# A change to a kernel

A Trainium2 kernel in raw Bass. Each change is traced through the code before it is run; then its result is given, and at the end why.

## The inputs

From the reference program:

~~~python
kernel_name = 'mk_cond_resid_d4_seqx_r4_c06ce8'
~~~

The reference program's inputs, by name, type and shape:

~~~text
x: float32 [32, 256, 256]
cond_1024: float32 [32, 256]
L0_cond_W_z: float32 [256, 256]
L0_cond_U_z: float32 [256, 256]
L0_cond_C_z: float32 [256, 256]
L0_cond_b_z: float32 [256]
L0_cond_W_r: float32 [256, 256]
L0_cond_U_r: float32 [256, 256]
L0_cond_C_r: float32 [256, 256]
L0_cond_b_r: float32 [256]
L0_cond_W: float32 [256, 256]
L0_cond_U: float32 [256, 256]
L0_cond_C: float32 [256, 256]
L0_cond_b: float32 [256]
L1_cond_W: float32 [256, 512]
L1_cond_b: float32 [256]
L1_cond_alpha: float32 [256]
L2_cond_W_f: float32 [256, 256]
L2_cond_b_f: float32 [256]
L2_cond_W_i: float32 [256, 256]
L2_cond_b_i: float32 [256]
L2_cond_W_h: float32 [256, 256]
L2_cond_b_h: float32 [256]
L3_cond_base_up: float32 [256, 256]
L3_cond_base_down: float32 [256, 256]
L3_cond_ln_gamma: float32 [256]
L3_cond_ln_beta: float32 [256]
L3_cond_W1: float32 [256, 256]
L3_cond_bias1: float32 [256]
L3_cond_W2: float32 [256, 8192]
L3_cond_bias2: float32 [8192]
~~~

## The kernel

This version passes the check below.

~~~python
import concourse.bass as bass
from concourse import mybir
from contextlib import ExitStack
B, T, D, R = 32, 256, 256, 8
P = 128
HALVES, SLABS, BLK = 2, 4, 32
SLAB = D // SLABS
SLOT = 4
BODY = 2 * SLOT
T_PAD = T + BODY
GB = 4
GROUPS = B // GB
COLS = 2 * T
EPS, LN_EPS = 1e-8, 1e-5
def build_program(nc, io):
    fp32, bf16 = mybir.dt.float32, mybir.dt.bfloat16
    ALU, ACT = mybir.AluOpType, mybir.ActivationFunctionType
    ctx = ExitStack()
    with ctx:
        def sb(name, shape, dt=fp32):
            return ctx.enter_context(nc.sbuf_tensor(name, shape, dt))
        def pb(name, shape):
            return ctx.enter_context(nc.psum_tensor(name, shape, fp32))
        def sem(name):
            return ctx.enter_context(nc.semaphore(name))
        wx = sb("wx", [P, HALVES, SLABS, 3, SLAB])
        cx = sb("cx", [P, HALVES, SLABS, 3, SLAB])
        urz = sb("urz", [P, HALVES, SLABS, 2, SLAB])
        uh = sb("uh", [P, HALVES, SLABS, SLAB])
        wz1 = sb("wz1", [P, HALVES, SLABS, SLAB])
        wh1 = sb("wh1", [P, HALVES, SLABS, SLAB])
        bias_rows = sb("bias_rows", [P, 4, SLAB])
        cond_f = sb("cond_f", [P, HALVES, B])
        leak = sb("leak", [P, HALVES, B])
        const_row = sb("const_row", [P, 4, SLAB])
        rest1 = sb("rest1", [P, 4, SLAB])
        rest2 = sb("rest2", [P, 4, SLAB])
        const_parts = [sb(f"const_part{n}", [P, 4, SLAB], bf16) for n in range(3)]
        ident = sb("ident", [P, P], bf16)
        x_in = sb("x_in", [P, 2, SLOT, HALVES, B])
        rz = sb("rz", [P, 2, 2, SLAB])
        cand = sb("cand", [P, 2, SLAB])
        h = sb("h", [P, 2, SLAB])
        h_f = sb("h_f", [P, 2, HALVES, B])
        x1_f = sb("x1_f", [P, 2, HALVES, B])
        rh = sb("rh", [P, 2, SLAB])
        rh_f = sb("rh_f", [P, 2, HALVES, B])
        zh = sb("zh", [P, 2, SLAB])
        kept = sb("kept", [P, 2, SLAB])
        moved = sb("moved", [P, 2, SLAB])
        gate = sb("gate", [P, 2, SLAB])
        gate_f = sb("gate_f", [P, 2, HALVES, B])
        gx = sb("gx", [P, 2, HALVES, B])
        leaked = sb("leaked", [P, 2, HALVES, B])
        pre1 = sb("pre1", [P, 2, HALVES, B])
        h1_f = sb("h1_f", [P, 2, HALVES, B])
        x2 = sb("x2", [P, HALVES, B, T])
        wl2 = sb("wl2", [P, HALVES, 3, HALVES, P])
        bl2 = sb("bl2", [P, 3, HALVES])
        wdown = sb("wdown", [P, HALVES, HALVES, P])
        wup = sb("wup", [P, HALVES, HALVES, P])
        w1 = sb("w1", [P, HALVES, HALVES, P])
        bias1 = sb("bias1", [P, HALVES])
        w2 = sb("w2", [P, 2048])
        bias2_f = sb("bias2_f", [P, 2, R, HALVES])
        bias2_b = sb("bias2_b", [P, 2, 512])
        cond_rows = sb("cond_rows", [P, D])
        cond_slab = sb("cond_slab", [P, SLAB])
        gamma = sb("gamma", [P, SLAB])
        beta = sb("beta", [P, SLAB])
        stats = sb("stats", [P, 6])
        mean_var = sb("mean_var", [P, 2])
        var_eps = sb("var_eps", [P, 1])
        std = sb("std", [P, 1])
        rstd = sb("rstd", [P, 1])
        normed = sb("normed", [P, SLAB])
        scaled = sb("scaled", [P, SLAB])
        ada = sb("ada", [P, SLAB])
        ada_f = sb("ada_f", [P, HALVES, B])
        hid_f = sb("hid_f", [P, HALVES, B])
        rank_in = sb("rank_in", [P, 2, HALVES, B, R])
        rank_b = sb("rank_b", [P, 2, 512])
        rank_out = sb("rank_out", [P, 2, GROUPS, D])
        f_t = sb("f_t", [P, 2, COLS])
        i_t = sb("i_t", [P, 2, COLS])
        c_t = sb("c_t", [P, 2, COLS])
        s_t = sb("s_t", [P, COLS])
        rec = sb("rec", [P, 2, COLS])
        fn = sb("fn", [P, COLS])
        fe = sb("fe", [P, COLS])
        ic = sb("ic", [P, 2, COLS])
        ni = sb("ni", [P, 2, COLS])
        wrev = sb("wrev", [P, COLS])
        wn = urz[:].rearrange("p a b c e -> p (a b c e)")[:, 0:2 * COLS].rearrange("p (k c) -> p k c", k=2)
        csum = cx[:].rearrange("p a b c e -> p (a b c e)")[:, 0:2 * COLS].rearrange("p (k c) -> p k c", k=2)
        dec = sb("dec", [P, COLS])
        hid2 = wx[:].rearrange("p a b c e -> p (a b c e)")[:, 0:2 * COLS].rearrange("p (k c) -> p k c", k=2)
        cond_g = sb("cond_g", [P, HALVES, GB])
        x3 = sb("x3", [P, HALVES, GB, T])
        rin_g = sb("rin_g", [P, 2, HALVES, GB, BLK])
        rout_g = sb("rout_g", [P, 2, D])
        u_s = sb("u_s", [P, T])
        v_s = sb("v_s", [P, T])
        mid = w2[:].rearrange("p (q h t) -> p q h t", q=GB, h=HALVES)
        y = sb("y", [P, 2, HALVES, T])
        banks = [pb(f"bank{n}", [P, 512]) for n in range(8)]
        pre_a = banks[0:2]
        pre_g = banks[2:4]
        weights_in = sem("weights_in")
        tail_in = sem("tail_in")
        w2_in = [sem("w2_in0"), sem("w2_in1")]
        ident_zero, ident_done = sem("ident_zero"), sem("ident_done")
        x_loaded = [sem("x_loaded0"), sem("x_loaded1")]
        const_pre, const_row_done, part_done, rest_done = (
            sem("const_pre"), sem("const_row_done"), sem("part_done"), sem("rest_done"))
        first_pre, first_rz, first_cand, first_h, first_hf = (
            sem("first_pre"), sem("first_rz"), sem("first_cand"), sem("first_h"), sem("first_hf"))
        leak_done = sem("leak_done")
        rz_pre, cand_pre, gate_pre = sem("rz_pre"), sem("cand_pre"), sem("gate_pre")
        rz_done, cand_done, gate_done, h1_done = sem("rz_done"), sem("cand_done"), sem("gate_done"), sem("h1_done")
        rh_done, rhf_done, zh_done, kept_done = sem("rh_done"), sem("rhf_done"), sem("zh_done"), sem("kept_done")
        gatef_done, gx_done, pre1_done = sem("gatef_done"), sem("gx_done"), sem("pre1_done")
        moved_done, h_done, hf_done, x1_done = sem("moved_done"), sem("h_done"), sem("hf_done"), sem("x1_done")
        leaked_done, x2_done = sem("leaked_done"), sem("x2_done")
        ln_step, std_done, ada_done, hid_pre, hid_done = (
            sem("ln_step"), sem("std_done"), sem("ada_done"), sem("hid_pre"), sem("hid_done"))
        w2_used, rin_pre, rin_done, rb_pre, rb_done = (
            sem("w2_used"), sem("rin_pre"), sem("rin_done"), sem("rb_pre"), sem("rb_done"))
        scratch_out, rout_in = sem("scratch_out"), sem("rout_in")
        pad_done = sem("pad_done")
        l2_pre, f_done, i_done, c_done = sem("l2_pre"), sem("f_done"), sem("i_done"), sem("c_done")
        s_done, rec_done, fn_done, fe_done, ic_done, ni_done = (
            sem("s_done"), sem("rec_done"), sem("fn_done"), sem("fe_done"), sem("ic_done"), sem("ni_done"))
        wrev_done, wn_done, csum_done, dec_done, hid2_done, x3_done = (
            sem("wrev_done"), sem("wn_done"), sem("csum_done"), sem("dec_done"), sem("hid2_done"), sem("x3_done"))
        stage_done = sem("stage_done")
        u_pre, u_done, mid_pre, mid_done, v_pre, v_done, out_pre, y_done = (
            sem("u_pre"), sem("u_done"), sem("mid_pre"), sem("mid_done"), sem("v_pre"), sem("v_done"),
            sem("out_pre"), sem("y_done"))
        y_stored = [sem("y_stored0"), sem("y_stored1")]
        WEIGHT_LOADS = [(wx, "wx"), (cx, "cx"), (bias_rows, "bias_rows"), (cond_f, "cond_f"), (urz, "urz"),
                        (uh, "uh"), (wz1, "wz1"), (wh1, "wh1"), (leak, "alpha")]
        TAIL_LOADS = [(cond_rows, "cond_rows"), (cond_slab, "cond_slab"), (gamma, "gamma"), (beta, "beta"),
                      (w1, "w1"), (bias1, "bias1"), (bias2_f, "bias2_f"), (bias2_b, "bias2_b"),
                      (wl2, "wl2"), (bl2, "bl2"), (wdown, "wdown"), (wup, "wup")]
        W2_PIECES = 8
        STAGED = 5
        scratch = io["scratch"]
        block = ctx.enter_context(nc.Block())
        @block.sync
        def _(sp):
            for dst, name in WEIGHT_LOADS:
                sp.dma_start(dst[:], io[name]).then_inc(weights_in, 16)
            for s in range(2):
                sp.dma_start(x_in[:, s], io["x"][:, s * SLOT:(s + 1) * SLOT]).then_inc(x_loaded[s], 16)
            for dst, name in TAIL_LOADS:
                sp.dma_start(dst[:], io[name]).then_inc(tail_in, 16)
            with sp.Fori(0, T // BODY) as n:
                for s in range(2):
                    sp.wait_ge(x1_done, n * BODY + (s + 1) * SLOT)
                    sp.dma_start(x_in[:, s], io["x"][:, bass.ds(n * BODY + BODY + s * SLOT, SLOT)]
                                 ).then_inc(x_loaded[s], 16)
            for k in range(W2_PIECES):
                if k >= 2:
                    sp.wait_ge(w2_used, k - 1)
                half = (k % 2) * 1024
                sp.dma_start(w2[:, half:half + 1024].rearrange("p (h n) -> p h n", h=HALVES),
                             io["w2"][:, :, k * 512:(k + 1) * 512]).then_inc(w2_in[k % 2], 16)
            for k in range(W2_PIECES):
                sp.wait_ge(w2_used, W2_PIECES + k - 1)
                half = (k % 2) * 1024
                sp.dma_start(w2[:, half:half + 1024].rearrange("p (h n) -> p h n", h=HALVES),
                             io["w2"][:, :, 4096 + k * 512:4096 + (k + 1) * 512]
                             ).then_inc(w2_in[k % 2], 16)
            sp.wait_ge(rb_done, 2)
            for q in range(SLABS):
                for w in range(2):
                    sp.dma_start(scratch[w, :, 2 * q:2 * q + 2, :].rearrange("b r d -> b (r d)"),
                                 rank_b[32 * q:32 * q + 32, w, :]).then_inc(scratch_out, 16)
            sp.wait_ge(scratch_out, 16 * 2 * SLABS)
            sp.wait_ge(pad_done, 2)
            for q in range(GB):
                for w in range(2):
                    sp.dma_start(rank_out[32 * q:32 * q + R, w],
                                 scratch[w].rearrange("(g q) r d -> q r g d", q=GB)[q]).then_inc(rout_in, 16)
            sp.sem_inc(y_stored[0], 1)
            sp.sem_inc(y_stored[1], 1)
            with sp.Fori(0, GROUPS) as g:
                for q in range(GB):
                    sp.wait_ge(y_done, g * GB + q + 2)
                    sp.dma_start(io["out"][:, :, bass.ds(g * GB + q, 1), :].rearrange("p h o t -> p h (o t)"),
                                 y[:, q % 2]).then_inc(y_stored[q % 2], 16)
            for s in range(2):
                sp.wait_ge(y_stored[s], 16 * B // 2 + 1)
        @block.gpsimd
        def _(pool):
            pool.memset(ident[:], 0.0).then_inc(ident_zero, 1)
            pool.wait_ge(ident_zero, 1)
            pool.affine_select(out=ident[:], in_=ident[:], compare_op=ALU.not_equal, fill=1.0, base=0,
                               pattern=[[-1, P]], channel_multiplier=1).then_inc(ident_done, 1)
            pool.memset(rin_g[:], 0.0).then_inc(pad_done, 1)
            pool.memset(rank_out[:], 0.0).then_inc(pad_done, 1)
            pool.sem_inc(x2_done, 1)
            pool.sem_inc(y_done, 1)
            pool.wait_ge(leak_done, 1)
            pool.tensor_tensor(leaked[:, 0], leak[:], cond_f[:], ALU.mult).then_inc(leaked_done, 1)
            with pool.Fori(0, T // BODY) as n:
                for u in range(BODY):
                    t = n * BODY + u
                    pool.wait_ge(h1_done, t + 2)
                    pool.tensor_tensor(leaked[:, (u + 1) % 2], leak[:], h1_f[:, u % 2],
                                       ALU.mult).then_inc(leaked_done, 1)
                    pool.tensor_tensor(x2[:, :, :, t], x1_f[:, u % 2], h1_f[:, u % 2],
                                       ALU.add).then_inc(x2_done, 1)
            pool.wait_ge(pad_done, 2)
            pool.wait_ge(rin_done, 4)
            pool.wait_ge(rout_in, 16 * 2 * GB)
            with pool.Fori(0, GROUPS) as g:
                pool.wait_ge(y_done, g * GB + 1)
                for w in range(2):
                    pool.tensor_copy(rin_g[:, w, :, :, 0:R], rank_in[:, w, :, bass.ds(g * GB, GB), :]
                                     ).then_inc(stage_done, 1)
                    pool.tensor_copy(rout_g[:, w, :], rank_out[:, w, bass.ds(g, 1), :]
                                     .rearrange("p o d -> p (o d)")).then_inc(stage_done, 1)
                pool.tensor_copy(cond_g[:], cond_f[:, :, bass.ds(g * GB, GB)]).then_inc(stage_done, 1)
                for unit in range(4):
                    k, c = unit % 2, g * 4 + unit
                    pool.wait_ge(c_done, c + 1)
                    pool.tensor_tensor(ic[:, k], i_t[:, k], c_t[:, k], ALU.mult).then_inc(ic_done, 1)
                    pool.wait_ge(rec_done, c + 1)
                    pool.wait_ge(ic_done, c + 1)
                    pool.tensor_tensor(ni[:, k], ic[:, k], rec[:, k], ALU.mult).then_inc(ni_done, 1)
        @block.scalar
        def _(act):
            act.wait_ge(first_pre, 1)
            act.activation(rz[:, 0].rearrange("p a e -> p (a e)"), pre_a[0][:, 0:128],
                           ACT.Sigmoid).then_inc(first_rz, 1)
            act.activation(cand[:, 0], pre_a[0][:, 128:192], ACT.Tanh).then_inc(first_cand, 1)
            with act.Fori(0, T // BODY) as n:
                for u in range(BODY):
                    t, now, nxt = n * BODY + u, u % 2, (u + 1) % 2
                    act.wait_ge(rz_pre, t + 1)
                    act.activation(rz[:, nxt].rearrange("p a e -> p (a e)"), pre_a[nxt][:, 0:128],
                                   ACT.Sigmoid).then_inc(rz_done, 1)
                    act.wait_ge(gate_pre, t + 1)
                    act.activation(gate[:, now], pre_g[now][:, 0:SLAB], ACT.Sigmoid).then_inc(gate_done, 1)
                    act.wait_ge(cand_pre, t + 1)
                    act.activation(cand[:, nxt], pre_a[nxt][:, 128:192], ACT.Tanh).then_inc(cand_done, 1)
                    act.wait_ge(pre1_done, t + 1)
                    act.activation(h1_f[:, now], pre1[:, now], ACT.Tanh).then_inc(h1_done, 1)
            act.wait_ge(ln_step, 3)
            act.activation(std[:], var_eps[:], ACT.Sqrt).then_inc(std_done, 1)
            act.wait_ge(hid_pre, 1)
            for m in range(HALVES):
                act.activation(hid_f[:, m], banks[4][:, m * B:(m + 1) * B], ACT.Gelu,
                               bias=bias1[:, m:m + 1]).then_inc(hid_done, 1)
            with act.Fori(0, GROUPS) as g:
                for unit in range(4):
                    k, c = unit % 2, g * 4 + unit
                    m = unit % 2
                    for mat, (dst, fun, done) in enumerate(
                            ((f_t, ACT.Sigmoid, f_done), (i_t, ACT.Sigmoid, i_done), (c_t, ACT.Identity, c_done))):
                        act.wait_ge(l2_pre, g * 12 + unit * 3 + mat + 1)
                        if mat == 0 and unit >= 2:
                            act.wait_ge(wn_done, c - 1)
                        act.activation(dst[:, k], banks[(unit * 3 + mat) % 4][:], fun,
                                       bias=bl2[:, mat, m:m + 1]).then_inc(done, 1)
                act.wait_ge(u_pre, g + 1)
                act.activation(u_s[:], banks[4][:, 0:T], ACT.Copy).then_inc(u_done, 1)
                for q in range(GB):
                    act.wait_ge(mid_pre, g * GB + q + 1)
                    act.activation(mid[:, q].rearrange("p h t -> p (h t)"), banks[5 + q % 3][:],
                                   ACT.Gelu).then_inc(mid_done, 1)
                act.wait_ge(v_pre, g + 1)
                act.activation(v_s[:], banks[4][:, 0:T], ACT.Copy).then_inc(v_done, 1)
        @block.vector
        def _(dve):
            dve.wait_ge(weights_in, 16 * len(WEIGHT_LOADS))
            dve.tensor_scalar(leak[:], leak[:], -1.0, 1.0, ALU.mult, ALU.add).then_inc(leak_done, 1)
            dve.tensor_copy(h1_f[:, 1], cond_f[:]).then_inc(h1_done, 1)
            dve.wait_ge(const_pre, 1)
            dve.tensor_tensor(const_row[:, 0:3].rearrange("p a e -> p (a e)"), pre_a[0][:, 0:192],
                              bias_rows[:, 0:3].rearrange("p a e -> p (a e)"), ALU.add).then_inc(const_row_done, 1)
            dve.tensor_copy(const_row[:, 3], bias_rows[:, 3]).then_inc(const_row_done, 1)
            dve.wait_ge(const_row_done, 2)
            dve.tensor_copy(const_parts[0][:], const_row[:]).then_inc(part_done, 1)
            dve.wait_ge(part_done, 1)
            dve.tensor_tensor(rest1[:], const_row[:], const_parts[0][:], ALU.subtract).then_inc(rest_done, 1)
            dve.wait_ge(rest_done, 1)
            dve.tensor_copy(const_parts[1][:], rest1[:]).then_inc(part_done, 1)
            dve.wait_ge(part_done, 2)
            dve.tensor_tensor(rest2[:], rest1[:], const_parts[1][:], ALU.subtract).then_inc(rest_done, 1)
            dve.wait_ge(rest_done, 2)
            dve.tensor_copy(const_parts[2][:], rest2[:]).then_inc(part_done, 1)
            dve.wait_ge(first_cand, 1)
            dve.tensor_tensor(h[:, 0], rz[:, 0, 1], cand[:, 0], ALU.mult).then_inc(h_done, 1)
            dve.wait_ge(h_done, 1)
            dve.transpose(h_f[:, 0].rearrange("p h b -> p (h b)"), h[:, 0]).then_inc(hf_done, 1)
            dve.wait_ge(x_loaded[0], 16)
            dve.wait_ge(hf_done, 1)
            dve.tensor_tensor(x1_f[:, 0], x_in[:, 0, 0], h_f[:, 0], ALU.add).then_inc(x1_done, 1)
            with dve.Fori(0, T // BODY) as n:
                for u in range(BODY):
                    t, now, nxt = n * BODY + u, u % 2, (u + 1) % 2
                    slot, at = ((u + 1) // SLOT) % 2, (u + 1) % SLOT
                    dve.wait_ge(rz_done, t + 1)
                    dve.tensor_tensor(rh[:, nxt], rz[:, nxt, 0], h[:, now], ALU.mult).then_inc(rh_done, 1)
                    dve.tensor_tensor(zh[:, nxt], rz[:, nxt, 1], h[:, now], ALU.mult).then_inc(zh_done, 1)
                    dve.wait_ge(rh_done, t + 1)
                    dve.transpose(rh_f[:, nxt].rearrange("p h b -> p (h b)"), rh[:, nxt]).then_inc(rhf_done, 1)
                    dve.wait_ge(zh_done, t + 1)
                    dve.tensor_tensor(kept[:, nxt], h[:, now], zh[:, nxt], ALU.subtract).then_inc(kept_done, 1)
                    dve.wait_ge(gate_done, t + 1)
                    dve.transpose(gate_f[:, now].rearrange("p h b -> p (h b)"), gate[:, now]).then_inc(gatef_done, 1)
                    dve.wait_ge(gatef_done, t + 1)
                    dve.tensor_tensor(gx[:, now], gate_f[:, now], x1_f[:, now], ALU.mult).then_inc(gx_done, 1)
                    dve.wait_ge(cand_done, t + 1)
                    dve.tensor_tensor(moved[:, nxt], rz[:, nxt, 1], cand[:, nxt], ALU.mult).then_inc(moved_done, 1)
                    dve.wait_ge(gx_done, t + 1)
                    dve.wait_ge(leaked_done, t + 1)
                    dve.tensor_tensor(pre1[:, now], gx[:, now], leaked[:, now], ALU.add).then_inc(pre1_done, 1)
                    dve.wait_ge(moved_done, t + 1)
                    dve.wait_ge(kept_done, t + 1)
                    dve.tensor_tensor(h[:, nxt], kept[:, nxt], moved[:, nxt], ALU.add).then_inc(h_done, 1)
                    dve.wait_ge(h_done, t + 2)
                    dve.transpose(h_f[:, nxt].rearrange("p h b -> p (h b)"), h[:, nxt]).then_inc(hf_done, 1)
                    if at == 0:
                        dve.wait_ge(x_loaded[slot], (n + 1 + (1 if slot == 0 else 0)) * 16)
                    dve.wait_ge(x2_done, t + 1)
                    dve.wait_ge(hf_done, t + 2)
                    dve.tensor_tensor(x1_f[:, nxt], x_in[:, slot, at], h_f[:, nxt], ALU.add).then_inc(x1_done, 1)
            dve.wait_ge(tail_in, 16 * len(TAIL_LOADS))
            dve.bn_stats(stats[:], cond_rows[:]).then_inc(ln_step, 1)
            dve.wait_ge(ln_step, 1)
            dve.bn_aggr(mean_var[:], stats[:]).then_inc(ln_step, 1)
            dve.wait_ge(ln_step, 2)
            dve.tensor_scalar(var_eps[:], mean_var[:, 1:2], LN_EPS, None, ALU.add).then_inc(ln_step, 1)
            dve.wait_ge(std_done, 1)
            dve.reciprocal(rstd[:], std[:]).then_inc(ln_step, 1)
            dve.wait_ge(ln_step, 4)
            dve.tensor_scalar(normed[:], cond_slab[:], mean_var[:, 0:1], rstd[:, 0:1],
                              ALU.subtract, ALU.mult).then_inc(ln_step, 1)
            dve.wait_ge(ln_step, 5)
            dve.tensor_tensor(scaled[:], normed[:], gamma[:], ALU.mult).then_inc(ln_step, 1)
            dve.wait_ge(ln_step, 6)
            dve.tensor_tensor(ada[:], scaled[:], beta[:], ALU.add).then_inc(ln_step, 1)
            dve.wait_ge(ln_step, 7)
            dve.transpose(ada_f[:].rearrange("p h b -> p (h b)"), ada[:]).then_inc(ada_done, 1)
            dve.wait_ge(rin_pre, 1)
            for w in range(2):
                for m in range(HALVES):
                    src = banks[w][:].rearrange("p (r m b) -> p m b r", r=R, m=HALVES)[:, m]
                    bias = bias2_f[:, w, :, m].rearrange("p (o r) -> p o r", o=1).broadcast_to([P, B, R])
                    dve.tensor_tensor(rank_in[:, w, m], src, bias, ALU.add).then_inc(rin_done, 1)
            dve.wait_ge(rb_pre, 1)
            for w in range(2):
                dve.tensor_tensor(rank_b[:, w], banks[2 + w][:], bias2_b[:, w], ALU.add).then_inc(rb_done, 1)
            with dve.Fori(0, GROUPS) as g:
                for unit in range(4):
                    k, c, m, hf = unit % 2, g * 4 + unit, unit % 2, unit // 2
                    dve.wait_ge(i_done, c + 1)
                    dve.scalar_tensor_tensor(s_t[:], f_t[:, k], EPS, i_t[:, k],
                                             ALU.add, ALU.add).then_inc(s_done, 1)
                    dve.wait_ge(s_done, c + 1)
                    dve.reciprocal(rec[:, k], s_t[:]).then_inc(rec_done, 1)
                    dve.wait_ge(rec_done, c + 1)
                    dve.tensor_tensor(fn[:], f_t[:, k], rec[:, k], ALU.mult).then_inc(fn_done, 1)
                    dve.wait_ge(fn_done, c + 1)
                    dve.tensor_scalar(fe[:], fn[:], EPS, None, ALU.add).then_inc(fe_done, 1)
                    dve.wait_ge(fe_done, c + 1)
                    for b in range(2):
                        rev = slice(b * T, (b + 1) * T)
                        dve.tensor_tensor_scan(wrev[:, rev][:, ::-1], fe[:, rev][:, ::-1],
                                               fe[:, rev][:, ::-1], 1.0, ALU.mult, ALU.bypass
                                               ).then_inc(wrev_done, 1)
                    if unit == 0:
                        dve.wait_ge(stage_done, (g + 1) * STAGED)
                    for b in range(2):
                        col = slice(b * T, (b + 1) * T)
                        q = 2 * hf + b
                        dve.tensor_tensor_scan(dec[:, col], fe[:, col], fe[:, col],
                                               cond_g[:, m, q:q + 1], ALU.mult, ALU.bypass).then_inc(dec_done, 1)
                    dve.wait_ge(wrev_done, 2 * c + 2)
                    dve.wait_ge(ni_done, c + 1)
                    dve.tensor_tensor(wn[:, k], wrev[:], ni[:, k], ALU.mult).then_inc(wn_done, 1)
                    dve.wait_ge(wn_done, c + 1)
                    for b in range(2):
                        col = slice(b * T, (b + 1) * T)
                        dve.tensor_tensor_scan(csum[:, k, col], wn[:, k, col], wn[:, k, col],
                                               0.0, ALU.add, ALU.bypass).then_inc(csum_done, 1)
                    dve.wait_ge(csum_done, 2 * c + 2)
                    dve.wait_ge(dec_done, 2 * c + 2)
                    dve.tensor_tensor(hid2[:, k], csum[:, k], dec[:], ALU.add).then_inc(hid2_done, 1)
                    dve.wait_ge(hid2_done, c + 1)
                    dve.tensor_tensor(x3[:, m, 2 * hf:2 * hf + 2, :].rearrange("p q t -> p (q t)"),
                                      x2[:, m, bass.ds(g * GB + 2 * hf, 2), :].rearrange("p q t -> p (q t)"),
                                      hid2[:, k], ALU.add).then_inc(x3_done, 1)
                for q in range(GB):
                    dve.wait_ge(out_pre, g * GB + q + 1)
                    dve.wait_ge(y_stored[q % 2], (g * 2 + q // 2) * 16 + 1)
                    dve.scalar_tensor_tensor(y[:, q % 2], x3[:, :, q, :], 2.0,
                                             banks[5 + (GB + q) % 3][:].rearrange("p (h t) -> p h t", h=HALVES),
                                             ALU.mult, ALU.add).then_inc(y_done, 1)
        @block.tensor
        def _(pe):
            def tiles(out, lo, n, stationary, moving, start=False):
                for k in range(HALVES):
                    for j in range(SLABS):
                        mm = pe.matmul(out[32 * j:32 * j + 32, lo:lo + n], stationary[:, k, :], moving(k, j),
                                       start=start and k == 0, stop=k == 1, tile_position=(0, 32 * j),
                                       skip_group_check=True)
                return mm
            def constants(out, lo, n):
                for part in range(3):
                    mm = pe.matmul(out[:, 0:n], ident[:],
                                   const_parts[part][:].rearrange("p a e -> p (a e)")[:, lo:lo + n],
                                   start=part == 0, stop=False, skip_group_check=True)
                return mm
            flat3 = lambda w: (lambda k, j: w[:, k, j].rearrange("p a e -> p (a e)"))
            flat1 = lambda w: (lambda k, j: w[:, k, j])
            pe.wait_ge(weights_in, 16 * len(WEIGHT_LOADS))
            tiles(pre_a[0], 0, 3 * SLAB, cond_f, flat3(cx), start=True).then_inc(const_pre, 1)
            pe.wait_ge(part_done, 3)
            pe.wait_ge(ident_done, 1)
            pe.wait_ge(x_loaded[0], 16)
            constants(pre_a[0], 0, 3 * SLAB)
            tiles(pre_a[0], 0, 3 * SLAB, x_in[:, 0, 0], flat3(wx)).then_inc(first_pre, 1)
            with pe.Fori(0, T // BODY) as n:
                for u in range(BODY):
                    t, now, nxt = n * BODY + u, u % 2, (u + 1) % 2
                    slot, at = ((u + 1) // SLOT) % 2, (u + 1) % SLOT
                    if at == 0:
                        pe.wait_ge(x_loaded[slot], (n + 1 + (1 if slot == 0 else 0)) * 16)
                    constants(pre_a[nxt], 0, 3 * SLAB)
                    tiles(pre_a[nxt], 0, 3 * SLAB, x_in[:, slot, at], flat3(wx))
                    pe.wait_ge(hf_done, t + 1)
                    tiles(pre_a[nxt], 0, 2 * SLAB, h_f[:, now], flat3(urz)).then_inc(rz_pre, 1)
                    constants(pre_g[now], 3 * SLAB, SLAB)
                    pe.wait_ge(x1_done, t + 1)
                    tiles(pre_g[now], 0, SLAB, x1_f[:, now], flat1(wz1))
                    pe.wait_ge(h1_done, t + 1)
                    tiles(pre_g[now], 0, SLAB, h1_f[:, nxt], flat1(wh1)).then_inc(gate_pre, 1)
                    pe.wait_ge(rhf_done, t + 1)
                    tiles(pre_a[nxt], 2 * SLAB, SLAB, rh_f[:, nxt], flat1(uh)).then_inc(cand_pre, 1)
            pe.wait_ge(tail_in, 16 * len(TAIL_LOADS))
            pe.wait_ge(ada_done, 1)
            for m in range(HALVES):
                for k in range(HALVES):
                    mm = pe.matmul(banks[4][:, m * B:(m + 1) * B], w1[:, k, m], ada_f[:, k],
                                   start=k == 0, stop=k == 1)
            mm.then_inc(hid_pre, 1)
            pe.wait_ge(hid_done, 2)
            pe.wait_ge(cand_done, T)
            pe.wait_ge(gate_done, T)
            for piece in range(W2_PIECES):
                pe.wait_ge(w2_in[piece % 2], 16 * (piece // 2 + 1))
                half = (piece % 2) * 1024
                for tile in range(4):
                    at = piece * 4 + tile
                    for k in range(HALVES):
                        col = half + k * 512 + tile * P
                        mm = pe.matmul(banks[at // 16][:, (at % 16) * B:(at % 16 + 1) * B], w2[:, col:col + P],
                                       hid_f[:, k], start=k == 0, stop=k == 1)
                mm.then_inc(w2_used, 1)
                if piece == W2_PIECES - 1:
                    pe.matmul(banks[4][0:32, 64:96], w1[:, 0, 0, 0:32], ada_f[:, 0], start=True,
                              stop=True).then_inc(rin_pre, 1)
            for piece in range(W2_PIECES):
                pe.wait_ge(w2_in[piece % 2], 16 * ((W2_PIECES + piece) // 2 + 1))
                half = (piece % 2) * 1024
                w, q = piece // 4, piece % 4
                for k in range(HALVES):
                    mm = pe.matmul(banks[2 + w][32 * q:32 * q + 32, :], hid_f[:, k],
                                   w2[:, half + k * 512:half + (k + 1) * 512],
                                   start=k == 0, stop=k == 1, tile_position=(0, 32 * q))
                mm.then_inc(w2_used, 1)
            pe.matmul(banks[4][0:32, 64:96], w1[:, 0, 0, 0:32], ada_f[:, 0], start=True,
                      stop=True).then_inc(rb_pre, 1)
            pe.wait_ge(x2_done, T + 1)
            pe.wait_ge(rin_done, 4)
            pe.wait_ge(rb_done, 2)
            with pe.Fori(0, GROUPS) as g:
                for unit in range(4):
                    m, hf = unit % 2, unit // 2
                    for mat in range(3):
                        at = unit * 3 + mat
                        if at >= 4:
                            prev = at - 4
                            pe.wait_ge((f_done, i_done, c_done)[prev % 3], g * 4 + prev // 3 + 1)
                        for k in range(HALVES):
                            mm = pe.matmul(banks[at % 4][:], wl2[:, k, mat, m],
                                           x2[:, k, bass.ds(g * GB + 2 * hf, 2), :].rearrange("p q t -> p (q t)"),
                                           start=k == 0, stop=k == 1)
                        mm.then_inc(l2_pre, 1)
                pe.wait_ge(x3_done, (g + 1) * 4)
                pe.wait_ge(stage_done, (g + 1) * STAGED)
                for k in range(HALVES):
                    for q in range(GB):
                        mm = pe.matmul(banks[4][32 * q:32 * q + 32, 0:T], rin_g[:, 0, k, q], x3[:, k, q],
                                       start=k == 0, stop=k == 1, tile_position=(0, 32 * q))
                mm.then_inc(u_pre, 1)
                def dense(q, bank, weights, moving, w, low, done):
                    for m in range(HALVES):
                        for k in range(HALVES):
                            pe.matmul(banks[bank][:, m * T:(m + 1) * T], weights[:, k, m], moving(k, q),
                                      start=k == 0, stop=False, skip_group_check=True)
                        if m == 0 and q == 0:
                            pe.wait_ge(done, g + 1)
                        mm = pe.matmul(banks[bank][:, m * T:(m + 1) * T],
                                       rout_g[32 * q:32 * q + R, w, m * P:(m + 1) * P],
                                       low[32 * q:32 * q + R, :], start=False, stop=True,
                                       tile_position=(32 * q, 0), skip_group_check=True)
                    return mm
                for q in range(GB):
                    if q == 3:
                        pe.wait_ge(mid_done, g * GB + 1)
                    dense(q, 5 + q % 3, wdown, lambda k, q: x3[:, k, q], 1, u_s, u_done).then_inc(mid_pre, 1)
                pe.wait_ge(mid_done, (g + 1) * GB)
                for k in range(HALVES):
                    for q in range(GB):
                        mm = pe.matmul(banks[4][32 * q:32 * q + 32, 0:T], rin_g[:, 1, k, q], mid[:, q, k],
                                       start=k == 0, stop=k == 1, tile_position=(0, 32 * q))
                mm.then_inc(v_pre, 1)
                for q in range(GB):
                    if q == 3:
                        pe.wait_ge(y_done, g * GB + 2)
                    dense(q, 5 + (GB + q) % 3, wup, lambda k, q: mid[:, q, k], 0, v_s, v_done).then_inc(out_pre, 1)
def _rows(w):
    n = w.shape[1]
    return w.reshape(SLABS, HALVES, BLK, n).transpose(0, 2, 1, 3).reshape(P, HALVES, n)
def _cols(w):
    s = w.shape[:-1]
    w = w.reshape(*s, SLABS, HALVES, BLK)
    n = len(s)
    return w.transpose(*range(n), n + 1, n, n + 2).reshape(*s, HALVES, P)
def _slabs(np, ws):
    return np.stack([_rows(w).reshape(P, HALVES, SLABS, SLAB) for w in ws], axis=3)
def _part(v):
    return v.reshape(SLABS, HALVES, BLK).transpose(0, 2, 1).reshape(P, HALVES)
def kernel(**inputs):
    import numpy as np
    import concourse.bacc as bacc
    from concourse.bass_utils import run_bass_kernel_spmd
    a = {k: np.asarray(v) for k, v in inputs.items()}
    cond = a["cond_1024"]
    slab_rows = lambda v: np.repeat(v.reshape(SLABS, 1, SLAB), B, axis=1).reshape(P, SLAB)
    x = a["x"].reshape(B, T, SLABS, HALVES, BLK).transpose(2, 4, 1, 3, 0).reshape(P, T, HALVES, B)
    x_pad = np.zeros((P, T_PAD, HALVES, B), x.dtype)
    x_pad[:, :T] = x
    w2 = _rows(a["L3_cond_W2"]).reshape(P, HALVES, 4, D, R)
    w2 = _cols(w2.transpose(0, 1, 2, 4, 3))
    w2 = w2[:, :, [2, 1, 0, 3]].reshape(P, HALVES, 4 * R * D)
    b2 = _cols(a["L3_cond_bias2"].reshape(4, D, R).transpose(0, 2, 1))
    host = {
        "x": x_pad,
        "wx": _slabs(np, [a["L0_cond_W_r"], a["L0_cond_W_z"], a["L0_cond_W"]]),
        "cx": _slabs(np, [a["L0_cond_C_r"], a["L0_cond_C_z"], a["L0_cond_C"]]),
        "urz": _slabs(np, [a["L0_cond_U_r"], a["L0_cond_U_z"]]),
        "uh": _slabs(np, [a["L0_cond_U"]])[:, :, :, 0],
        "wz1": _slabs(np, [a["L1_cond_W"][:, D:].T])[:, :, :, 0],
        "wh1": _slabs(np, [a["L1_cond_W"][:, :D].T])[:, :, :, 0],
        "bias_rows": np.stack([slab_rows(a[k]) for k in ("L0_cond_b_r", "L0_cond_b_z", "L0_cond_b", "L1_cond_b")],
                              axis=1),
        "cond_f": _rows(cond.T),
        "alpha": np.repeat(_part(a["L1_cond_alpha"])[:, :, None], B, axis=2),
        "wl2": np.stack([_cols(_rows(a[k].T)) for k in ("L2_cond_W_f", "L2_cond_W_i", "L2_cond_W_h")], axis=2),
        "bl2": np.stack([_part(a[k]) for k in ("L2_cond_b_f", "L2_cond_b_i", "L2_cond_b_h")], axis=1),
        "wdown": _cols(_rows(a["L3_cond_base_down"])),
        "wup": _cols(_rows(a["L3_cond_base_up"].T)),
        "w1": _cols(_rows(a["L3_cond_W1"])),
        "bias1": _part(a["L3_cond_bias1"]),
        "w2": w2,
        "bias2_f": b2[[2, 1]].transpose(3, 0, 1, 2),
        "bias2_b": np.repeat(b2[[0, 3]].reshape(2, SLABS, 1, 512).transpose(1, 2, 0, 3), B, axis=1).reshape(P, 2, 512),
        "cond_rows": np.concatenate([cond] * SLABS, axis=0),
        "cond_slab": cond.reshape(B, SLABS, SLAB).transpose(1, 0, 2).reshape(P, SLAB),
        "gamma": slab_rows(a["L3_cond_ln_gamma"]),
        "beta": slab_rows(a["L3_cond_ln_beta"]),
    }
    nc = bacc.Bacc("TRN2", target_bir_lowering=False, num_devices=1)
    arrays, io = {}, {}
    for name, v in host.items():
        v = np.ascontiguousarray(v)
        arrays[f"in_{name}"] = v
        io[name] = nc.dram_tensor(f"in_{name}", v.shape, mybir.dt.from_np(v.dtype), kind="ExternalInput").ap()
    io["scratch"] = nc.dram_tensor("scratch", (2, B, R, D), mybir.dt.float32, kind="Internal").ap()
    io["out"] = nc.dram_tensor("out_0", (P, HALVES, B, T), mybir.dt.float32, kind="ExternalOutput").ap()
    build_program(nc, io)
    r = run_bass_kernel_spmd(nc, [arrays], core_ids=[0])
    y = r.results[0]["out_0"]
    return y.reshape(SLABS, BLK, HALVES, B, T).transpose(3, 4, 0, 2, 1).reshape(B, T, D)
~~~

## The check

Each version is built for the chip and then run in the instruction-level simulator with its race detector on. The run must end, and the outputs must be finite and agree with the reference within bounds. A version can fail by a data race, a semaphore race, a deadlock, NaN or inf, wrong values, a read of memory that it has not written, or a refusal by the build. The simulator fills memory that was never written with NaN and refuses most reads of bytes that still belong to an earlier tile.

## Change 1, to the kernel above

~~~diff
--- before.py
+++ after.py
@@ -38,16 +38,15 @@
         const_parts = [sb(f"const_part{n}", [P, 4, SLAB], bf16) for n in range(3)]
         ident = sb("ident", [P, P], bf16)
         x_in = sb("x_in", [P, 2, SLOT, HALVES, B])
-        rz = sb("rz", [P, 2, 2, SLAB])
-        cand = sb("cand", [P, 2, SLAB])
-        h = sb("h", [P, 2, SLAB])
+        r_gate = sb("r_gate", [P, 2, SLAB])
+        zero_z = sb("zero_z", [P, 2, SLAB, 2])
+        cand_kept = sb("cand_kept", [P, 2, SLAB, 2])
+        none_h = sb("none_h", [P, 2, SLAB, 2])
         h_f = sb("h_f", [P, 2, HALVES, B])
         x1_f = sb("x1_f", [P, 2, HALVES, B])
         rh = sb("rh", [P, 2, SLAB])
         rh_f = sb("rh_f", [P, 2, HALVES, B])
         zh = sb("zh", [P, 2, SLAB])
-        kept = sb("kept", [P, 2, SLAB])
-        moved = sb("moved", [P, 2, SLAB])
         gate = sb("gate", [P, 2, SLAB])
         gate_f = sb("gate_f", [P, 2, HALVES, B])
         gx = sb("gx", [P, 2, HALVES, B])
@@ -113,14 +112,15 @@
         x_loaded = [sem("x_loaded0"), sem("x_loaded1")]
         const_pre, const_row_done, part_done, rest_done = (
             sem("const_pre"), sem("const_row_done"), sem("part_done"), sem("rest_done"))
-        first_pre, first_rz, first_cand, first_h, first_hf = (
-            sem("first_pre"), sem("first_rz"), sem("first_cand"), sem("first_h"), sem("first_hf"))
+        first_pre, first_z, first_cand = (
+            sem("first_pre"), sem("first_z"), sem("first_cand"))
+        zero_done = sem("zero_done")
         leak_done = sem("leak_done")
         rz_pre, cand_pre, gate_pre = sem("rz_pre"), sem("cand_pre"), sem("gate_pre")
-        rz_done, cand_done, gate_done, h1_done = sem("rz_done"), sem("cand_done"), sem("gate_done"), sem("h1_done")
+        r_done, z_done, cand_done, gate_done, h1_done = sem("r_done"), sem("z_done"), sem("cand_done"), sem("gate_done"), sem("h1_done")
         rh_done, rhf_done, zh_done, kept_done = sem("rh_done"), sem("rhf_done"), sem("zh_done"), sem("kept_done")
         gatef_done, gx_done, pre1_done = sem("gatef_done"), sem("gx_done"), sem("pre1_done")
-        moved_done, h_done, hf_done, x1_done = sem("moved_done"), sem("h_done"), sem("hf_done"), sem("x1_done")
+        h_done, hf_done, x1_done = sem("h_done"), sem("hf_done"), sem("x1_done")
         leaked_done, x2_done = sem("leaked_done"), sem("x2_done")
         ln_step, std_done, ada_done, hid_pre, hid_done = (
             sem("ln_step"), sem("std_done"), sem("ada_done"), sem("hid_pre"), sem("hid_done"))
@@ -233,19 +233,21 @@
         @block.scalar
         def _(act):
             act.wait_ge(first_pre, 1)
-            act.activation(rz[:, 0].rearrange("p a e -> p (a e)"), pre_a[0][:, 0:128],
-                           ACT.Sigmoid).then_inc(first_rz, 1)
-            act.activation(cand[:, 0], pre_a[0][:, 128:192], ACT.Tanh).then_inc(first_cand, 1)
+            act.wait_ge(zero_done, 1)
+            act.activation(zero_z[:, 0, :, 1], pre_a[0][:, SLAB:2 * SLAB], ACT.Sigmoid).then_inc(first_z, 1)
+            act.activation(cand_kept[:, 0, :, 0], pre_a[0][:, 2 * SLAB:3 * SLAB], ACT.Tanh).then_inc(first_cand, 1)
             with act.Fori(0, T // BODY) as n:
                 for u in range(BODY):
                     t, now, nxt = n * BODY + u, u % 2, (u + 1) % 2
                     act.wait_ge(rz_pre, t + 1)
-                    act.activation(rz[:, nxt].rearrange("p a e -> p (a e)"), pre_a[nxt][:, 0:128],
-                                   ACT.Sigmoid).then_inc(rz_done, 1)
+                    act.activation(r_gate[:, nxt], pre_a[nxt][:, 0:SLAB], ACT.Sigmoid).then_inc(r_done, 1)
+                    act.activation(zero_z[:, nxt, :, 1], pre_a[nxt][:, SLAB:2 * SLAB],
+                                   ACT.Sigmoid).then_inc(z_done, 1)
                     act.wait_ge(gate_pre, t + 1)
                     act.activation(gate[:, now], pre_g[now][:, 0:SLAB], ACT.Sigmoid).then_inc(gate_done, 1)
                     act.wait_ge(cand_pre, t + 1)
-                    act.activation(cand[:, nxt], pre_a[nxt][:, 128:192], ACT.Tanh).then_inc(cand_done, 1)
+                    act.activation(cand_kept[:, nxt, :, 0], pre_a[nxt][:, 2 * SLAB:3 * SLAB],
+                                   ACT.Tanh).then_inc(cand_done, 1)
                     act.wait_ge(pre1_done, t + 1)
                     act.activation(h1_f[:, now], pre1[:, now], ACT.Tanh).then_inc(h1_done, 1)
             act.wait_ge(ln_step, 3)
@@ -276,6 +278,7 @@
         @block.vector
         def _(dve):
             dve.wait_ge(weights_in, 16 * len(WEIGHT_LOADS))
+            dve.memset(zero_z[:], 0.0).then_inc(zero_done, 1)
             dve.tensor_scalar(leak[:], leak[:], -1.0, 1.0, ALU.mult, ALU.add).then_inc(leak_done, 1)
             dve.tensor_copy(h1_f[:, 1], cond_f[:]).then_inc(h1_done, 1)
             dve.wait_ge(const_pre, 1)
@@ -293,9 +296,10 @@
             dve.wait_ge(rest_done, 2)
             dve.tensor_copy(const_parts[2][:], rest2[:]).then_inc(part_done, 1)
             dve.wait_ge(first_cand, 1)
-            dve.tensor_tensor(h[:, 0], rz[:, 0, 1], cand[:, 0], ALU.mult).then_inc(h_done, 1)
+            dve.tensor_tensor(none_h[:, 0, :, 1], zero_z[:, 0, :, 1], cand_kept[:, 0, :, 0],
+                              ALU.mult).then_inc(h_done, 1)
             dve.wait_ge(h_done, 1)
-            dve.transpose(h_f[:, 0].rearrange("p h b -> p (h b)"), h[:, 0]).then_inc(hf_done, 1)
+            dve.transpose(h_f[:, 0].rearrange("p h b -> p (h b)"), none_h[:, 0, :, 1]).then_inc(hf_done, 1)
             dve.wait_ge(x_loaded[0], 16)
             dve.wait_ge(hf_done, 1)
             dve.tensor_tensor(x1_f[:, 0], x_in[:, 0, 0], h_f[:, 0], ALU.add).then_inc(x1_done, 1)
@@ -303,27 +307,31 @@
                 for u in range(BODY):
                     t, now, nxt = n * BODY + u, u % 2, (u + 1) % 2
                     slot, at = ((u + 1) // SLOT) % 2, (u + 1) % SLOT
-                    dve.wait_ge(rz_done, t + 1)
-                    dve.tensor_tensor(rh[:, nxt], rz[:, nxt, 0], h[:, now], ALU.mult).then_inc(rh_done, 1)
-                    dve.tensor_tensor(zh[:, nxt], rz[:, nxt, 1], h[:, now], ALU.mult).then_inc(zh_done, 1)
+                    dve.wait_ge(r_done, t + 1)
+                    dve.tensor_tensor(rh[:, nxt], r_gate[:, nxt], none_h[:, now, :, 1], ALU.mult).then_inc(rh_done, 1)
                     dve.wait_ge(rh_done, t + 1)
                     dve.transpose(rh_f[:, nxt].rearrange("p h b -> p (h b)"), rh[:, nxt]).then_inc(rhf_done, 1)
+                    dve.wait_ge(z_done, t + 1)
+                    dve.tensor_tensor(zh[:, nxt], zero_z[:, nxt, :, 1], none_h[:, now, :, 1],
+                                      ALU.mult).then_inc(zh_done, 1)
                     dve.wait_ge(zh_done, t + 1)
-                    dve.tensor_tensor(kept[:, nxt], h[:, now], zh[:, nxt], ALU.subtract).then_inc(kept_done, 1)
+                    dve.tensor_tensor(cand_kept[:, nxt, :, 1], none_h[:, now, :, 1], zh[:, nxt],
+                                      ALU.subtract).then_inc(kept_done, 1)
                     dve.wait_ge(gate_done, t + 1)
                     dve.transpose(gate_f[:, now].rearrange("p h b -> p (h b)"), gate[:, now]).then_inc(gatef_done, 1)
                     dve.wait_ge(gatef_done, t + 1)
                     dve.tensor_tensor(gx[:, now], gate_f[:, now], x1_f[:, now], ALU.mult).then_inc(gx_done, 1)
                     dve.wait_ge(cand_done, t + 1)
-                    dve.tensor_tensor(moved[:, nxt], rz[:, nxt, 1], cand[:, nxt], ALU.mult).then_inc(moved_done, 1)
+                    dve.wait_ge(kept_done, t + 1)
+                    dve.tensor_tensor_scan(none_h[:, nxt].rearrange("p e a -> p (e a)"),
+                                           zero_z[:, nxt].rearrange("p e a -> p (e a)"),
+                                           cand_kept[:, nxt].rearrange("p e a -> p (e a)"),
+                                           0.0, ALU.mult, ALU.add).then_inc(h_done, 1)
                     dve.wait_ge(gx_done, t + 1)
                     dve.wait_ge(leaked_done, t + 1)
                     dve.tensor_tensor(pre1[:, now], gx[:, now], leaked[:, now], ALU.add).then_inc(pre1_done, 1)
-                    dve.wait_ge(moved_done, t + 1)
-                    dve.wait_ge(kept_done, t + 1)
-                    dve.tensor_tensor(h[:, nxt], kept[:, nxt], moved[:, nxt], ALU.add).then_inc(h_done, 1)
                     dve.wait_ge(h_done, t + 2)
-                    dve.transpose(h_f[:, nxt].rearrange("p h b -> p (h b)"), h[:, nxt]).then_inc(hf_done, 1)
+                    dve.transpose(h_f[:, nxt].rearrange("p h b -> p (h b)"), none_h[:, nxt, :, 1]).then_inc(hf_done, 1)
                     if at == 0:
                         dve.wait_ge(x_loaded[slot], (n + 1 + (1 if slot == 0 else 0)) * 16)
                     dve.wait_ge(x2_done, t + 1)
@@ -441,6 +449,7 @@
                     pe.wait_ge(h1_done, t + 1)
                     tiles(pre_g[now], 0, SLAB, h1_f[:, nxt], flat1(wh1)).then_inc(gate_pre, 1)
                     pe.wait_ge(rhf_done, t + 1)
+                    pe.wait_ge(z_done, t + 1)
                     tiles(pre_a[nxt], 2 * SLAB, SLAB, rh_f[:, nxt], flat1(uh)).then_inc(cand_pre, 1)
             pe.wait_ge(tail_in, 16 * len(TAIL_LOADS))
             pe.wait_ge(ada_done, 1)
~~~

### Trace

1. Diff hunks in order.
 - SBUF: `rz`, `cand`, `h`, `kept` and `moved` go; `r_gate` [P,2,64] and the pair buffers `zero_z`, `cand_kept`, `none_h` [P,2,64,2] come.
 - Semaphores: `first_rz`, `first_h`, `first_hf`, `rz_done` and `moved_done` go; `first_z`, `zero_done`, `r_done` and `z_done` come.
 - Scalar: the sigmoid is split into r and z, with strided outputs into `zero_z[..., 1]` and `cand_kept[..., 0]`, on banks `pre_a[0:2]`.
 - Vector prologue: memset of `zero_z`; first h goes to `none_h[:, 0, :, 1]`.
 - Vector loop: `zh` moves after the rh transpose, kept goes into `cand_kept[..., 1]`, and one scan replaces `moved` and the add, placed before `pre1`.
 - Tensor: one added `pe.wait_ge(z_done, t + 1)`.

2. Space. Growth is 3584 - 3072 = 512 bytes per partition. The passing total nears the limit, so it is added up.
 - `wx` through `wh1`: 22528. `bias_rows` 1024, `cond_f` and `leak` 512, const rows and rests 3072, parts 1536, `ident` 256, `x_in` 2048: 30976.
 - `rz` 1024 and fifteen step buffers of 512: 39680. `x2` 65536: 105216. `wl2` 6144, `bl2` 24, three square weights 6144, `bias1` 8, `w2` 8192: 125728.
 - `bias2_f` 128, `bias2_b` 4096, `cond_rows` 1024, slab/gamma/beta 768, small statistics 44, five of 256: 133068.
 - `rank_in`, `rank_b`, `rank_out` 24576; `f_t`, `i_t`, `c_t` 12288; `s_t` through `dec` 22528: 192460.
 - `cond_g` 32, `x3` 8192, `rin_g` and `rout_g` 4096, `u_s` and `v_s` 2048, `y` 4096: 210924.
 With 512 more it is 211436. The Trainium skill's SBUF page gives about 208 KiB usable. That leaves about 1,400 bytes; rounding the few tiny tensors up costs some two hundred. It fits.

3. Does the scan compute h? The operands are `zero_z`, `cand_kept`, initial 0.0, `ALU.mult, ALU.add`. The tail use `fe, fe, 1.0, ALU.mult, ALU.bypass` is a running product, so op0 joins in0 with the state and op1 joins in1. For element e, position 0: 0 * state + cand = cand. Position 1: z * cand + (h - z*h) = new h. It lands in `none_h[:, nxt, e, 1]`. The next pair starts by multiplying the finite state by 0, so nothing crosses between elements. The old formula was kept + z*cand, the same value. Length is 128 on all three operands, and the flattening of `e a` is contiguous.

4. Are all scan inputs written? Even positions of `zero_z` come from `dve.memset(zero_z[:], 0.0)` for both slots; only position 1 is overwritten, by Scalar. `cand_kept[:, nxt, :, 0]` comes from tanh and `[..., 1]` from the subtract. `none_h[:, 0, :, 0]` is unwritten at the start, but every reader takes `[..., 1]`, so it closes.

5. Memset against Scalar's first write: `act.wait_ge(zero_done, 1)` stands before `first_z`. The scan's read of the zeros has a chain: memset, `zero_done`, Scalar, `z_done`, Vector. The memset waits only on the weights, so Scalar's wait cannot cycle.

6. Prologue. Vector waits `first_cand` 1 and reads both `zero_z[:, 0, :, 1]` and the candidate. The z activation has no wait of its own. The skill's tensor-engine page calls ACT strict FIFO, and the candidate activation is behind the z one on that engine. Both read and write shapes are [P,64]. `h_done` 1 then gates the transpose, giving `hf_done` 1.

7. Trip t=0, now=0, nxt=1. PE fills bank 1 and raises `rz_pre` to 1. Scalar writes `r_gate[1]` (`r_done` 1) and `zero_z[1]` (`z_done` 1). Vector waits `r_done` 1, multiplies with `none_h[:, 0, :, 1]`, transposes after `rh_done` 1, and raises `rhf_done` 1. It waits `z_done` 1, then zh, kept after `zh_done` 1. The scan waits `cand_done` 1 and `kept_done` 1 and raises `h_done` to 2; `dve.wait_ge(h_done, t + 2)` matches.

8. Bank conflict on `pre_a[nxt]`: `rhf_done` now follows only the r read, so the z read could overlap the `uh` matmuls in the same bank. The new `pe.wait_ge(z_done, t + 1)` sits directly before `tiles(pre_a[nxt], 2 * SLAB, ...)`. The z activation is finished there. The PE work before it goes to `pre_g[now]`, banks 2 or 3. Closed.

9. Reuse of `pre_a[nxt]` by the next `constants` at trip t+2. PE passed `wait_ge(hf_done, t + 2)` in trip t+1; this follows `h_done` t+2, the scan of trip t, which waited `cand_done` t+1. The tanh read is finished. For bank 0 at t=1, `hf_done` 1 follows `first_cand`.

10. Slot reuse, middle trip t=101, now=1, nxt=0. Scalar overwrites `zero_z[0]` and `r_gate[0]` after `rz_pre` 102, which PE raises after `hf_done` 102; that count comes from trip 100, so scan 99 and rh, zh 99 (the last users of slot 0) are done. The `cand_kept[0]` tanh write comes later still. The kept write on Vector follows its own `h_done` 102 wait. The scan overwriting `none_h[0]` comes after kept of trip 100, whose `kept_done` 101 was waited.

11. Concurrent writers of `cand_kept[:, nxt]`: Scalar writes `[..., 0]`, Vector writes `[..., 1]`, and nothing orders the two. With fp32 pairs the elements are at bytes 8e..8e+3 and 8e+4..8e+7. No byte is shared, and the scan waits for both. A conflict would exist only for a detector that compares bounding ranges; by the access patterns there is none. The same holds for Scalar's z write beside the untouched zeros. This remains the residual doubt.

12. Moving the scan before `pre1`: `pre1` still waits `gx_done` and `leaked_done`. The scan waits `cand_done` t+1, needing `cand_pre`, needing `rhf_done` and `z_done`, both already available without `pre1`. Scalar itself runs tanh before waiting `pre1_done`. No cycle arises. `h_f[:, nxt]` is overwritten after `cand_done` t+1, past PE's reads of trip t-1.

13. Last trip t=255, nxt=0: `r_done`, `z_done` and `cand_done` reach 256, `h_done` and `hf_done` reach 257. The tail's `pe.wait_ge(cand_done, T)` and `gate_done` hold. No remaining line names `rz_done`, `moved_done`, `rz`, `h` or `kept`.

14. Operand legality. The scan has two SBUF inputs at partition 0 and an immediate initial value, fp32. The z and candidate activations read PSUM and write SBUF with step 2. `dve.transpose` now reads a [P,64] input with step 2; later dims of an AP are element steps along the partition, and the skill states only that both dims are multiples of 32, which 128 and 64 are. It states no unit-step condition.

15. Weighing: no ordering gap, wrong count or missing write follows. The riskiest new accesses are the z read of `pre_a[nxt]`, closed by `pe.wait_ge(z_done, t + 1)`, and the interleaved writes of `cand_kept`, disjoint by bytes and joined by the `cand_done` and `kept_done` waits. The forecast is a pass, with small doubt on detector granularity and the strided transpose.

Verdict before the run: it passes the check (chance of passing: 88 in 100).

### Result

The version passed the check.

## Why change 1 passed

A near version failed with a data race:

~~~text
PsumBankConflict: PSUM bank conflict (core 0): PE WRITE(bank1) and the earlier Activation READ(bank1) both use PSUM bank 1, partitions 0-31, and nothing orders them: the earlier instruction is Activation instruction #4 and engine PE is only synchronized with Activation instructions through #3.
Prior Instruction I-385 : ACT Activation out=[dt.float32@zero_z_set+129:[[256, 128], [2, 64]]] in=[dt.float32@bank1_set+64:[[512, 128], [1, 64]], 0, 1, 0] func=ActivationFunctionType.Sigmoid  update:S[z_done]++1
[cut]
~~~

From that version to this one:

~~~diff
--- before.py
+++ after.py
@@ -450,4 +450,5 @@
                     tiles(pre_g[now], 0, SLAB, h1_f[:, nxt], flat1(wh1)).then_inc(gate_pre, 1)
                     pe.wait_ge(rhf_done, t + 1)
+                    pe.wait_ge(z_done, t + 1)
                     tiles(pre_a[nxt], 2 * SLAB, SLAB, rh_f[:, nxt], flat1(uh)).then_inc(cand_pre, 1)
             pe.wait_ge(tail_in, 16 * len(TAIL_LOADS))
~~~

The risk is the split of one sigmoid into an r and a z activation that both read bank `pre_a[nxt]`. `rhf_done` now follows only the r read, through `r_done`, `rh_done` and the transpose. Vector waits for `z_done` only after that transpose, so nothing in `rhf_done` covers the z read. The line that keeps the order is `pe.wait_ge(z_done, t + 1)`, directly before `tiles(pre_a[nxt], 2 * SLAB, SLAB, rh_f[:, nxt], flat1(uh))`.

The near version lacks exactly that line. Its message names the z activation: output `zero_z_set+129` with step 2 (slot 1, position 1), input `bank1_set+64`, update `z_done`. Activation #4 fits the first trip: `first_z` and `first_cand` are #1 and #2, r is #3, z is #4. PE is synchronized through #3, which is what `rhf_done` carries. The PE write is cut from the message; it is likely the `uh` matmul into bank 1.

The deciding rule is in the message and in the Trainium skill's PSUM page: two engines on one bank and 32-partition quadrant need an order, even at different columns. In the passing kernel one activation read both r and z, so `rz_done` carried both reads into `rhf_done`.

The scan gives z * cand + kept because the zero at the first position of each pair clears the state.

The trace in hindsight. The forecast was right. Step 8 decided it: it found that `rhf_done` "now follows only the r read" and closed this with the `z_done` wait, the difference that the near run confirms. The space sum recounts to 211436 bytes, about 1,400 under the usable space of about 212,800, and the semaphore counts of steps 7, 10 and 13 agree with the loops. The pass settles two open doubts for the checker: the interleaved writes to `cand_kept` in step 11 and the step-2 transpose input in step 14. It settles neither for the chip.

To carry over. When one activation that reads a PSUM bank is split in two, trace each part's completion to the next PE write of that bank. A wait chain that carried the single read may carry only the first part.
